# A change to a kernel

A Trainium2 kernel in Tile for eight cores. Each change is traced through the code before it is run; then its result is given, and at the end why.

## The inputs

From the reference program:

~~~python
kernel_name = 'mk_conv_attn_hybrid_d2_conv_nchw512_r4_6087c5'
~~~

The reference program's inputs, by name, type and shape, before any split over the cores:

~~~text
x: bfloat16 [32, 128, 32, 32]
L0_conv_gn_w: bfloat16 [128]
L0_conv_gn_b: bfloat16 [128]
L0_conv_qkv_w: bfloat16 [384, 128]
L0_conv_qkv_b: bfloat16 [384]
L0_conv_proj_w: bfloat16 [128, 128]
L0_conv_proj_b: bfloat16 [128]
L1_attn_in_proj_w: bfloat16 [384, 128]
L1_attn_in_proj_b: bfloat16 [384]
L1_attn_out_w: bfloat16 [128, 128]
L1_attn_out_b: bfloat16 [128]
L1_attn_ln1_g: bfloat16 [128]
L1_attn_ln1_b: bfloat16 [128]
L1_attn_w1: bfloat16 [512, 128]
L1_attn_b1: bfloat16 [512]
L1_attn_w2: bfloat16 [128, 512]
L1_attn_b2: bfloat16 [128]
L1_attn_ln2_g: bfloat16 [128]
L1_attn_ln2_b: bfloat16 [128]
L1_ffn_kernel: bfloat16 [128, 128]
L1_ffn_bias: bfloat16 [128]
L1_ffn_input_scale: bfloat16 [1]
L1_ffn_kernel_scale: bfloat16 [1]
L1_ffn_output_grad_scale: bfloat16 [1]
~~~

## The kernel

This version passes the check below.

~~~python
import numpy as np
import ml_dtypes
from concourse import mybir
import concourse.bass as bass
from concourse.kernels.custom_comms.mesh import tile_mesh_allgather_device
from concourse.libnrt import ArmIdentity, get_dma_mask_from_physical
F32 = mybir.dt.float32
BF = mybir.dt.bfloat16
U16 = mybir.dt.uint16
I32 = mybir.dt.int32
A = mybir.AluOpType
AF = mybir.ActivationFunctionType
ET = mybir.EngineType
AX = mybir.AxisListType
NB = 4
CH = 512
def input_shard_spec():
    return {"x": (("core_a", "core_b", "hbm"), None, None, None)}
GAP = 2
LIVE = 8
PACE = 3
HEAD = 18
LAM = 1.0
HOLD = 1200
ALT = 100
HALVED = set()
PIECES3 = [(NB - 1, 0, 512), (NB - 1, 512, 1024)]
WARM = (8, 2, 1, 2)
RC_MAX = 1e25
RC_MIN = 1e-25
def _const_arrays():
    bf = ml_dtypes.bfloat16
    ident = np.eye(128, dtype=np.float32)
    cen = ident - 1.0 / 128
    sel = np.zeros((128, 2, 32), np.float32)
    for s in range(2):
        sel[:, s, 16 * s:16 * s + 16] = 1.0 / 128
    sc = np.zeros((128, 8), np.float32)
    for g in range(8):
        sc[16 * g, g] = 1.0
    cb = np.concatenate([ident, cen, sel.reshape(128, 64), sc], axis=1).astype(bf)
    grp = np.kron(np.eye(32), np.full((4, 4), 0.25)).astype(np.float32)
    c = np.arange(128)
    me = (((c >> 4) & 1) == 0).astype(np.float32)
    cf = np.concatenate([grp, me[:, None], 1 - me[:, None]], axis=1).astype(np.float32)
    return cb, cf
class Model:
    def __init__(self):
        self.e = {"pe": 0.0, "act": 0.0, "dve": 0.0, "pool": 0.0}
        self.t = 0.0
        self.out = 0.0
        self.slots = {"G": [0.0] * 8}
        self.used = []
        self.pool = True
    def begin(self, t):
        self.t = self.out = t
        self.used = []
    def slot(self, kind):
        q = self.slots[kind]
        f = q.pop(0)
        f = f if f < 1e11 else self.e["pe"] + 900
        q.append(1e12)
        self.e["pe"] = max(self.e["pe"], f)
        self.used.append((kind, q, len(q) - 1))
    def pe(self, cost):
        self.e["pe"] = max(self.e["pe"], self.t) + cost
    def op(self, eng, cost, after="pe"):
        t0 = max(self.t, self.e["pe"] + 170) if after == "pe" else self.out
        self.e[eng] = max(self.e[eng], t0) + cost
        self.out = max(self.out, self.e[eng] + 60)
    def fin(self, eng, cost):
        return max(self.e[eng], max(self.t, self.e["pe"] + 170)) + cost
    def end(self):
        self.out = max(self.out, self.e["pe"])
        for k, q in self.slots.items():
            for i, v in enumerate(q):
                if v == 1e12:
                    q[i] = self.out
        return self.out
def kernel(tc, ins, outs):
    nc = tc.nc
    out = outs[0]
    PS = bass.MemoryType.PSUM
    arms = {ArmIdentity(k, n=128).logical: ArmIdentity(k, n=128) for k in range(128)}
    cb_np, cf_np = _const_arrays()
    cb_d = nc.inline_tensor(cb_np, name="cst_bf")
    cf_d = nc.inline_tensor(cf_np, name="cst_f")
    M = Model()
    from contextlib import ExitStack
    with ExitStack() as es:
        P = lambda name, bufs, **k: es.enter_context(tc.tile_pool(name=name, bufs=bufs, **k))
        wp = P("wp", 1)
        bigp = P("big", 3)
        sl = P("sl", 1)
        class Sel:
            def __init__(self, pool):
                self.pool = pool
            def tile(self, shape, dt, tag, name, **k):
                if not safe[0]:
                    return self.pool.tile(shape, dt, tag=tag, name=name, **k)
                tag = {"zsq1": "zsq", "zsq2": "zsq", "zsq3": "zsq", "zsq4": "zsq", "z2": "z", "z3": "z", "z4": "z",
                       "aT": "zsq", "y": "q", "qE512": "zsq", "Pn": "hh", "sd": "hh", "y2": "On", "t2": "u", "yq": "k", "qw512": "xh"}.get(tag, tag)
                return sl.tile(shape, dt, tag="s" + tag, name="s" + name)
        safe = [False]
        big = Sel(bigp)
        wk = Sel(P("wk", 2))
        sm = Sel(P("sm", 4))
        psG = P("psG", 8, space=PS)
        V, S, T, GP = nc.vector, nc.scalar, nc.tensor, nc.gpsimd
        def G(shape=(128, 512), dt=F32):
            M.slot("G")
            return psG.tile(list(shape), dt, tag="G", name="g")
        def mm(o, l, r, start=True, stop=True):
            n = 1
            for d in r.shape[1:]:
                n *= d
            M.pe(max(25, n * 0.515))
            T.matmul(o, l, r, start=start, stop=stop)
        def tr(o, i):
            M.pe(66)
            T.transpose(o, i, ident)
        def evac(o, p, bias=None, relu=False):
            n = 1
            for d in o.shape[1:]:
                n *= d
            ca, cd = 50 + .83 * n + (94 if bias is not None else 0), 64 + 1.04 * n + (60 if bias is not None else 0)
            if M.fin("act", ca) <= M.fin("dve", cd):
                M.op("act", ca)
                if bias is None:
                    S.copy(o, p)
                else:
                    S.activation(o, p, AF.Relu if relu else AF.Identity, bias=bias)
            else:
                M.op("dve", cd)
                if bias is None:
                    V.tensor_copy(o, p)
                elif relu:
                    V.tensor_scalar(o, p, bias, 0.0, A.add, A.max)
                else:
                    V.tensor_scalar(o, p, bias, None, A.add)
        def tt(o, a, b, op):
            w = o.shape[-1] / 512
            fp = max(M.e["pool"], M.out) + 50 + 1060 * w
            fd = max(M.e["dve"], M.out) + (1 + LAM) * (60 + 300 * w)
            if fp < fd and M.pool and not safe[0]:
                M.op("pool", 50 + 1060 * w, "out")
                GP.tensor_tensor(o, a, b, op)
            else:
                M.op("dve", 60 + 300 * w, "out")
                V.tensor_tensor(o, a, b, op)
        def evac_sq(z, zsq, p, bias):
            w = z.shape[-1] / 512
            cd, ca, cs, cp = 120 + 540 * w, 144 + 427 * w, 60 + 300 * w, 50 + 1060 * w
            d0, a0 = M.fin("dve", cd), M.fin("act", ca)
            z0 = min(a0, d0) + 60
            zc = ca if a0 <= d0 else cd
            both = max(a0, d0) + LAM * (ca + cd)
            sdve = max(M.e["dve"] if a0 <= d0 else d0, z0) + cs + LAM * (zc + cs)
            spool = max(M.e["pool"], z0) + cp + LAM * zc if M.pool else 1e15
            if safe[0] or both < min(sdve, spool):
                M.op("dve", cd)
                V.tensor_scalar(z, p, bias, None, A.add)
                M.op("act", ca)
                S.activation(zsq, p, AF.Square, bias=bias)
            else:
                evac(z, p, bias)
                if spool < sdve:
                    M.op("pool", cp, "out")
                    GP.tensor_tensor(zsq, z, z, A.mult)
                else:
                    M.op("dve", cs, "out")
                    V.tensor_tensor(zsq, z, z, A.mult)
        S.preload_act_table_set("natural_log_exp_and_others")
        xs = [wp.tile([128, 1024], BF, name=f"xs{b}") for b in range(NB)]
        cb = wp.tile([128, 328], BF, name="cb")
        cf = wp.tile([128, 130], F32, name="cf")
        wqkv = wp.tile([128, 3, 128], BF, name="wqkv")
        rowsg = wp.tile([32, 128], BF, name="rowsg")
        V.memset(rowsg[:], 0.0)
        rows0 = wp.tile([32, 128], BF, name="rows0")
        rows1 = wp.tile([32, 128], BF, name="rows1")
        V.memset(rows0[:], 0.0)
        V.memset(rows1[:], 0.0)
        wpr = wp.tile([128, 128], BF, name="wpr")
        xv = [ins["x"][b].rearrange("c h w -> c (h w)") for b in range(NB)]
        dm = wp.tile([128, 512], BF, name="dm")
        V.memset(dm[:], 0.0)
        nc.sync.dma_start(out=xs[0][:, 0:512], in_=xv[0][:, 0:512])
        nc.scalar.dma_start(out=xs[0][:, 512:1024], in_=xv[0][:, 512:1024])
        nc.sync.dma_start(out=wqkv[:], in_=ins["L0_conv_qkv_w"].rearrange("(t o) c -> o t c", t=3))
        nc.sync.dma_start(out=cf[:], in_=cf_d[:])
        nc.scalar.dma_start(out=cb[:], in_=cb_d[:])
        nc.gpsimd.dma_start(out=rowsg[0:1, :], in_=ins["L0_conv_gn_w"].rearrange("(t c) -> t c", t=1))
        nc.gpsimd.dma_start(out=rowsg[1:2, :], in_=ins["L0_conv_gn_b"].rearrange("(t c) -> t c", t=1))
        nc.sync.dma_start(out=wpr[:], in_=ins["L0_conv_proj_w"][:, :])
        ri = {"L0_conv_gn_w": 0, "L0_conv_gn_b": 1}
        def load_rows(tile, src, engs):
            r0 = 0
            for i, (nm, n) in enumerate(src):
                ri[nm] = r0
                engs[i % len(engs)].dma_start(out=tile[r0:r0 + n, :], in_=ins[nm].rearrange("(t c) -> t c", t=n))
                r0 += n
        load_rows(rows0, [("L0_conv_qkv_b", 3), ("L0_conv_proj_b", 1)], [nc.gpsimd])
        nc.sync.dma_start(out=xs[1][:], in_=xv[1])
        win = wp.tile([128, 3, 128], BF, name="win")
        wo = wp.tile([128, 128], BF, name="wo")
        w1 = wp.tile([128, 4, 128], BF, name="w1")
        w2 = wp.tile([128, 512], BF, name="w2")
        wf = wp.tile([128, 128], BF, name="wf")
        scb = wp.tile([128, 2], BF, name="scb")
        nc.sync.dma_start(out=win[:], in_=ins["L1_attn_in_proj_w"].rearrange("(t o) c -> o t c", t=3))
        load_rows(rows1, [("L1_attn_in_proj_b", 3), ("L1_attn_out_b", 1), ("L1_attn_ln1_g", 1), ("L1_attn_ln1_b", 1),
                          ("L1_attn_b1", 4), ("L1_attn_b2", 1), ("L1_attn_ln2_g", 1), ("L1_attn_ln2_b", 1), ("L1_ffn_bias", 1)],
                  [nc.gpsimd, nc.sync])
        nc.sync.dma_start(out=wo[:], in_=ins["L1_attn_out_w"][:, :])
        nc.sync.dma_start(out=w1[:], in_=ins["L1_attn_w1"].rearrange("(t o) c -> o t c", t=4))
        nc.sync.dma_start(out=w2[:], in_=ins["L1_attn_w2"][:, :])
        nc.sync.dma_start(out=wf[:], in_=ins["L1_ffn_kernel"][:, :])
        nc.gpsimd.dma_start(out=scb[:, 0:1], in_=ins["L1_ffn_input_scale"].rearrange("(a b) -> a b", a=1).to_broadcast([128, 1]))
        nc.gpsimd.dma_start(out=scb[:, 1:2], in_=ins["L1_ffn_kernel_scale"].rearrange("(a b) -> a b", a=1).to_broadcast([128, 1]))
        for b in range(2, NB):
            nc.sync.dma_start(out=xs[b][:], in_=xv[b])
        ident = cb[:, 0:128]
        cen = cb[:, 128:256]
        grp = cf[:, 0:128]
        me, mo = cf[:, 128:129], cf[:, 129:130]
        def sel(s):
            return cb[:, 256 + 32 * s:288 + 32 * s]
        ones = wp.tile([128, 1], BF, name="ones")
        V.memset(ones[:], 1.0)
        epsc = wp.tile([128, 1], F32, name="epsc")
        V.memset(epsc[:], 1e-5)
        sel8 = wp.tile([128, 8, 128], BF, name="sel8")
        rcall = wp.tile([128, 2 * NB, 36], F32, name="rcall")
        cols = {}
        def columns(rows, key):
            pc = G((128, 32), BF)
            tc.keep_in_program_order(T.transpose(pc[:], rows[:], cb[0:32, 0:32]))
            colb = wp.tile([128, 32], BF, name="colb" + key)
            colf = wp.tile([128, 32], F32, name="colf" + key)
            tc.keep_in_program_order(V.tensor_copy(colf[:], pc[:]))
            if key != "g":
                V.tensor_copy(colb[:], pc[:])
            cols[key] = (colb, colf)
        def ck(nm):
            return "g" if "_gn_" in nm else "0" if nm.startswith("L0") else "1"
        def cB(nm, k=0, n=1):
            return cols[ck(nm)][0][:, ri[nm] + k:ri[nm] + k + n]
        def cF(nm, k=0, n=1):
            return cols[ck(nm)][1][:, ri[nm] + k:ri[nm] + k + n]
        scale0 = 128.0 ** -0.5
        W = {}
        gnst = [None] * NB
        def gnstats(b):
            st = sm.tile([128, 12], F32, tag="st", name="st")
            V.bn_stats(st[:, 0:6], xs[b][:, 0:512])
            V.bn_stats(st[:, 6:12], xs[b][:, 512:1024])
            mv = sm.tile([128, 2], F32, tag="mv", name="mv")
            V.bn_aggr(mv[:], st[:])
            V.scalar_tensor_tensor(mv[:, 1:2], mv[:, 0:1], mv[:, 0:1], mv[:, 1:2], A.mult, A.add)
            M.op("dve", 1450, "out")
            gnst[b] = mv
        gnc = [None] * NB
        gpr = [None] * NB
        vts = [None] * NB
        pts = {}
        def gn(b):
            mv = gnst[b]
            pm = G((128, 2))
            mm(pm[:], grp, mv[:])
            gm = sm.tile([128, 2], F32, tag="gm", name="gm")
            V.tensor_copy(gm[:], pm[:])
            ng = sm.tile([128, 1], F32, tag="ng", name="ng")
            V.scalar_tensor_tensor(ng[:], gm[:, 0:1], gm[:, 0:1], gm[:, 1:2], A.mult, A.subtract)
            M.op("dve", 200)
            rl = sm.tile([128, 1], F32, tag="rl", name="rl")
            S.activation(rl[:], ng[:], AF.Ln, bias=epsc[:], scale=-1.0)
            S.activation(rl[:], rl[:], AF.Exp, scale=-0.5)
            M.op("act", 340, "out")
            gw = cF("L0_conv_gn_w")
            mw = sm.tile([128, 1], F32, tag="mw", name="mw")
            V.tensor_scalar(mw[:], gm[:, 0:1], gw, -1.0, A.mult, A.mult)
            bbb = sm.tile([128, 1], BF, tag="bbb", name="bbb")
            V.tensor_scalar(bbb[:], mw[:], rl[:], cF("L0_conv_gn_b"), A.mult, A.add)
            L = sm.tile([128, 128], BF, tag="L", name="L")
            V.tensor_scalar(L[:], W["g0f"][:], rl[:], gw, A.mult, A.mult)
            asc = sm.tile([128, 1], F32, tag="asc", name="asc")
            V.tensor_scalar(asc[:], rl[:], W["gws"][:], None, A.mult)
            M.op("dve", 800, "out")
            yield
            g = big.tile([128, 1024], BF, tag="gp", name="gp")
            ps = [G(), G()]
            pb = G((128, 2))
            mm(pb[:, 0:1], W["g0b"][:], bbb[:])
            mm(ps[0][:], L[:], xs[b][:, 0:512])
            mm(pb[:, 1:2], W["r0b"][:], bbb[:])
            mm(ps[1][:], L[:], xs[b][:, 512:1024])
            be = sm.tile([128, 1], F32, tag="be", name="be")
            V.tensor_scalar(be[:], pb[:, 0:1], W["bqk"][:], asc[:], A.add, A.mult)
            M.op("dve", 150)
            V.tensor_scalar(g[:, 0:512], ps[0][:], asc[:], be[:], A.mult, A.add)
            M.op("dve", 660)
            S.activation(g[:, 512:1024], ps[1][:], AF.Identity, bias=be[:], scale=asc[:])
            M.op("act", 660)
            c1 = sm.tile([128, 1], F32, tag="c1", name="c1")
            V.tensor_scalar(c1[:], pb[:, 1:2], W["c0"][:], None, A.add)
            M.op("dve", 130)
            gnc[b] = c1
            gpr[b] = g
            yield
            yield from gn_v(b, rl)
        def gn_v(b, rl):
            R = sm.tile([128, 128], BF, tag="R", name="R")
            V.tensor_scalar(R[:], W["r0f"][:], rl[:], cF("L0_conv_gn_w"), A.mult, A.mult)
            vt = big.tile([128, 8, 129], BF, tag="vt", name="vt")
            (V if safe[0] else GP).memset(vt[:, :, 128:129], 1.0)
            for h in range(2):
                p = G()
                for j in range(4):
                    m = h * 4 + j
                    mm(p[:, j * 128:(j + 1) * 128], xs[b][:, m * 128:(m + 1) * 128], R[:])
                evac(vt[:, h * 4:(h + 1) * 4, 0:128], p[:].rearrange("p (j c) -> p j c", j=4))
                if h == 0:
                    yield
            vts[b] = vt
        def start0():
            pin = tc.keep_in_program_order
            xb = xs[0]
            pd = G()
            def warm(k, n=512):
                for _ in range(k):
                    pin(T.matmul(pd[:, 0:n], dm[:, 0:128], dm[:, 0:n], start=True, stop=True))
            def pm(o, l, r):
                pin(T.matmul(o, l, r, start=True, stop=True))
            warm(WARM[0])
            st = sm.tile([128, 12], F32, tag="st", name="st")
            pin(V.bn_stats(st[:, 0:6], xb[:, 0:512]))
            pin(V.bn_stats(st[:, 6:12], xb[:, 512:1024]))
            mv = sm.tile([128, 2], F32, tag="mv", name="mv")
            pin(V.bn_aggr(mv[:], st[:]))
            pin(V.scalar_tensor_tensor(mv[:, 1:2], mv[:, 0:1], mv[:, 0:1], mv[:, 1:2], A.mult, A.add))
            pq = G((128, 128))
            pm(pq[:], wqkv[:, 0, :], wqkv[:, 1, :])
            g0f = wp.tile([128, 128], F32, name="g0f")
            g0b = wp.tile([128, 128], BF, name="g0b")
            pin(S.copy(g0f[:], pq[:]))
            pin(S.copy(g0b[:], pq[:]))
            warm(WARM[1], 256)
            pgr = G((128, 2))
            pm(pgr[:], grp, mv[:])
            columns(rowsg, "g")
            pt = G((128, 128), BF)
            pin(T.transpose(pt[:], wpr[:], ident))
            wprT = wp.tile([128, 128], BF, name="wprT")
            pin(S.copy(wprT[:], pt[:]))
            gm = sm.tile([128, 2], F32, tag="gm", name="gm")
            pin(V.tensor_copy(gm[:], pgr[:]))
            ng = sm.tile([128, 1], F32, tag="ng", name="ng")
            pin(V.scalar_tensor_tensor(ng[:], gm[:, 0:1], gm[:, 0:1], gm[:, 1:2], A.mult, A.subtract))
            rl = sm.tile([128, 1], F32, tag="rl", name="rl")
            pin(S.activation(rl[:], ng[:], AF.Ln, bias=epsc[:], scale=-1.0))
            pin(S.activation(rl[:], rl[:], AF.Exp, scale=-0.5))
            gw = cF("L0_conv_gn_w")
            mw = sm.tile([128, 1], F32, tag="mw", name="mw")
            pin(V.tensor_scalar(mw[:], gm[:, 0:1], gw, -1.0, A.mult, A.mult))
            gws = wp.tile([128, 1], F32, name="gws")
            pin(V.tensor_scalar(gws[:], gw, scale0, None, A.mult))
            columns(rows0, "0")
            pr = G((128, 128))
            pm(pr[:], wqkv[:, 2, :], wprT[:])
            pk = G((128, 2))
            pm(pk[:, 0:1], wqkv[:, 1, :], cB("L0_conv_qkv_b", 0))
            pm(pk[:, 1:2], wprT[:], cB("L0_conv_qkv_b", 2))
            bbb = sm.tile([128, 1], BF, tag="bbb", name="bbb")
            pin(S.activation(bbb[:], mw[:], AF.Identity, bias=cF("L0_conv_gn_b"), scale=rl[:]))
            L = sm.tile([128, 128], BF, tag="L", name="L")
            pin(V.tensor_scalar(L[:], g0f[:], rl[:], gw, A.mult, A.mult))
            asc = sm.tile([128, 1], F32, tag="asc", name="asc")
            pin(V.tensor_scalar(asc[:], rl[:], gws[:], None, A.mult))
            bqk = wp.tile([128, 1], F32, name="bqk")
            pin(V.tensor_copy(bqk[:], pk[:, 0:1]))
            warm(WARM[2], 256)
            pb = G((128, 2))
            ps = [G(), G()]
            pm(pb[:, 0:1], g0b[:], bbb[:])
            pm(ps[0][:], L[:], xb[:, 0:512])
            pm(ps[1][:], L[:], xb[:, 512:1024])
            be = sm.tile([128, 1], F32, tag="be", name="be")
            pin(V.tensor_scalar(be[:], pb[:, 0:1], bqk[:], asc[:], A.add, A.mult))
            g = big.tile([128, 1024], BF, tag="gp", name="gp")
            pin(V.tensor_scalar(g[:, 0:256], ps[0][:, 0:256], asc[:], be[:], A.mult, A.add))
            pin(S.activation(g[:, 256:512], ps[0][:, 256:512], AF.Identity, bias=be[:], scale=asc[:]))
            pin(V.tensor_scalar(g[:, 512:1024], ps[1][:], asc[:], be[:], A.mult, A.add))
            r0f = wp.tile([128, 128], F32, name="r0f")
            r0b = wp.tile([128, 128], BF, name="r0b")
            pin(S.copy(r0f[:], pr[:]))
            pin(S.copy(r0b[:], pr[:]))
            warm(WARM[3], 256)
            gpr[0] = g
            W.update(g0f=g0f, g0b=g0b, gws=gws, wprT=wprT, r0f=r0f, r0b=r0b, bqk=bqk)
            M.e.update(pe=6200.0, act=6500.0, dve=6900.0)
            return pb, pk, bbb, rl
        def start0_v(pb, pk, bbb, rl):
            mm(pb[:, 1:2], W["r0b"][:], bbb[:])
            c0 = wp.tile([128, 1], F32, name="c0")
            V.tensor_scalar(c0[:], pk[:, 1:2], cF("L0_conv_proj_b"), None, A.add)
            c1 = sm.tile([128, 1], F32, tag="c1", name="c1")
            V.tensor_scalar(c1[:], pb[:, 1:2], c0[:], None, A.add)
            M.op("dve", 260)
            W["c0"] = c0
            gnc[0] = c1
            yield from gn_v(0, rl)
        def score0(b, c):
            PT = big.tile([128, 8, 512], BF, tag="PT", name="PT", bufs=3)
            pts[b, c] = PT
            if safe[0]:
                for n in range(4):
                    n0 = c * 512 + n * 128
                    ph = [G(), G()]
                    mx = sm.tile([128, 2], F32, tag="mx0", name="mx0")
                    for h in range(2):
                        mm(ph[h][:], gpr[b][:, n0:n0 + 128], xs[b][:, h * 512:(h + 1) * 512])
                        V.tensor_reduce(mx[:, h:h + 1], ph[h][:], op=A.max, axis=AX.X)
                    V.tensor_scalar(mx[:, 0:1], mx[:, 0:1], mx[:, 1:2], -1.0, A.max, A.mult)
                    Pn = wk.tile([128, 1024], BF, tag="Pn", name="Pn")
                    for h in range(2):
                        S.activation(Pn[:, h * 512:(h + 1) * 512], ph[h][:], AF.Exp, bias=mx[:, 0:1])
                    p = G((128, 8, 128), BF)
                    for m in range(8):
                        tr(p[:, m, :], Pn[:, m * 128:(m + 1) * 128])
                    V.tensor_copy(PT[:, :, n * 128:(n + 1) * 128], p[:])
                return
            for m in range(0, 8, 2):
                for h in range(2):
                    p = G()
                    mm(p[:], xs[b][:, (m + h) * 128:(m + h + 1) * 128], gpr[b][:, c * 512:(c + 1) * 512])
                    S.activation(PT[:, m + h, :], p[:], AF.Exp)
                    M.op("act", 478)
                yield
        def prep():
            GP.tensor_copy(sel8[:], cb[:, 320:328].unsqueeze(2).to_broadcast([128, 8, 128]))
            M.op("pool", 1000, "out")
            columns(rows1, "1")
            pw = G((128, 384), BF)
            for t in range(3):
                tr(pw[:, t * 128:(t + 1) * 128], win[:, t, :])
            winT = wp.tile([128, 384], BF, name="winT")
            evac(winT[:], pw[:])
            yield
            pw = G((128, 384))
            mm(pw[:], cen, winT[:])
            wq = wp.tile([128, 128], BF, name="wq")
            V.tensor_scalar(wq[:], pw[:, 0:128], 0.25, None, A.mult)
            wkv = wp.tile([128, 256], BF, name="wkv")
            evac(wkv[:], pw[:, 128:384])
            bq = wp.tile([128, 1], F32, name="bq")
            V.tensor_scalar(bq[:], cF("L1_attn_in_proj_b", 0), 0.25, None, A.mult)
            M.op("dve", 300, "out")
            yield
            pw = G((128, 512), BF)
            for t in range(4):
                tr(pw[:, t * 128:(t + 1) * 128], w1[:, t, :])
            w1T = wp.tile([128, 512], BF, name="w1T")
            evac(w1T[:], pw[:])
            pw = G((128, 128))
            mm(pw[:], wo[:], cen)
            cwo = wp.tile([128, 128], BF, name="cwo")
            evac(cwo[:], pw[:])
            yield
            w1g = wp.tile([128, 512], BF, name="w1g")
            V.tensor_scalar(w1g[:], w1T[:], cF("L1_attn_ln1_g"), None, A.mult)
            pw = G((128, 4))
            for t in range(4):
                mm(pw[:, t:t + 1], w1T[:, t * 128:(t + 1) * 128], cB("L1_attn_ln1_b"))
            b1e = wp.tile([128, 4], F32, name="b1e")
            V.tensor_tensor(b1e[:], pw[:], cF("L1_attn_b1", 0, 4), A.add)
            tmp = sm.tile([128, 1], BF, tag="tmpb", name="tmpb")
            V.tensor_scalar(tmp[:], cF("L1_attn_b2"), cF("L1_attn_ln1_b"), None, A.add)
            pw = G((128, 4))
            mm(pw[:, 0:1], cen, cB("L1_attn_out_b"), True, False)
            mm(pw[:, 0:1], cwo[:], cB("L1_attn_in_proj_b", 2), False, True)
            mm(pw[:, 1:2], cen, tmp[:])
            mm(pw[:, 2:3], cen, cB("L1_attn_ln2_b"))
            cz = wp.tile([128, 3], F32, name="cz")
            V.tensor_copy(cz[:], pw[:, 0:3])
            M.op("dve", 600)
            yield
            pw = G()
            for t in range(4):
                mm(pw[:, t * 128:(t + 1) * 128], w2[:, t * 128:(t + 1) * 128], cen)
            cw2 = wp.tile([128, 512], BF, name="cw2")
            evac(cw2[:], pw[:])
            cg1 = wp.tile([128, 128], BF, name="cg1")
            V.tensor_scalar(cg1[:], cen, cF("L1_attn_ln1_g"), None, A.mult)
            bfin = wp.tile([128, 1], F32, name="bfin")
            V.tensor_scalar(bfin[:], cF("L1_ffn_bias"), cF("L1_attn_ln2_b"), None, A.add)
            M.op("dve", 300)
            yield
            sc = wp.tile([128, 2], F32, name="sc")
            V.tensor_copy(sc[:], scb[:])
            s2 = wp.tile([128, 2], F32, name="s2")
            V.tensor_tensor(s2[:, 0:1], sc[:, 0:1], sc[:, 0:1], A.mult)
            V.tensor_scalar(s2[:, 1:2], s2[:, 0:1], 1e-5, None, A.mult)
            sin = wp.tile([128, 1], F32, name="sin")
            V.scalar_tensor_tensor(sin[:], sc[:, 0:1], -1.0, sc[:, 0:1], A.mult, A.max)
            isk = wp.tile([128, 1], F32, name="isk")
            V.reciprocal(isk[:], sc[:, 1:2])
            ky = wp.tile([128, 128], BF, name="ky")
            V.tensor_scalar(ky[:], wf[:], isk[:], None, A.mult)
            kq = wp.tile([128, 128], BF, name="kq")
            quant(kq[:], ky[:], [128, 128])
            kqs = wp.tile([128, 128], BF, name="kqs")
            V.tensor_scalar(kqs[:], kq[:], sin[:], sc[:, 1:2], A.mult, A.mult)
            M.op("dve", 1000, "out")
            W.update(wq=wq, wk=wkv[:, 0:128], wv=wkv[:, 128:256], bq=bq, cwo=cwo, cz=cz, w1g=w1g, b1e=b1e,
                     cw2=cw2, cg1=cg1, g2=cF("L1_attn_ln2_g"), bfin=bfin, s2=s2, kq=kqs)
        def quant(o, y, shape):
            E = wk.tile(shape, BF, tag="qE" + str(shape[1]), name="qE")
            V.tensor_scalar(E[:].bitcast(U16), y.bitcast(U16), 0x7F80, None, A.bitwise_and)
            V.tensor_scalar(E[:], E[:], 2.0 ** -6, 24.0, A.max, A.mult)
            M.op("dve", 410, "out")
            w_ = wk.tile(shape, BF, tag="qw" + str(shape[1]), name="qw")
            tt(w_[:], y, E[:], A.add)
            tt(w_[:], w_[:], E[:], A.subtract)
            V.tensor_scalar(o, w_[:], 448.0, -448.0, A.min, A.max)
            M.op("dve", 205, "out")
        def ln_apply(o, z, zsq, eps=None, scl=1.0, g=None):
            n = z.shape[-1]
            pv = G((128, 64))
            for s in range(2):
                for j in range(4):
                    c = (j * 128 + s * 64) if n == 512 else j * 64
                    M.pe(10)
                    T.matmul(pv[32 * j:32 * j + 32, :], sel(s), zsq[:, c:c + 64], start=s == 0, stop=s == 1)
            rs = sm.tile([128, 64], F32, tag="rs", name="rs")
            S.activation(rs[:], pv[:], AF.Ln, bias=epsc[:] if eps is None else eps, scale=scl)
            M.op("act", 200)
            rb = sm.tile([128, 64], BF, tag="rb", name="rb")
            S.activation(rb[:], rs[:], AF.Exp, scale=-0.5)
            M.op("act", 105, "out")
            yield
            pbc = G((128, n))
            for q in range(n // 64):
                mm(pbc[:, q * 64:(q + 1) * 64], sel8[:, q * 512 // n, :], rb[:])
            w = n / 512
            fa = M.fin("dve", 70 + 535 * w)
            fc = M.fin("act", 50 + 428 * w) + 60
            fb = min(max(M.e["dve"], fc) + 60 + 300 * w, max(M.e["pool"], fc) + 50 + 1060 * w)
            if fb + ALT < fa and not safe[0]:
                rbc = wk.tile([128, n], BF, tag="rbc", name="rbc")
                if g is None:
                    S.copy(rbc[:], pbc[:])
                else:
                    S.activation(rbc[:], pbc[:], AF.Copy, scale=g)
                M.op("act", 50 + 428 * w + (0 if g is None else 94))
                tt(o, z, rbc[:], A.mult)
            elif g is None:
                V.tensor_tensor(o, pbc[:], z, A.mult)
                M.op("dve", 70 + 535 * w)
            else:
                V.scalar_tensor_tensor(o, pbc[:], g, z, A.mult, A.mult)
                M.op("dve", 70 + 535 * w)
            yield
        def av0(b, c, On, rc0):
            for h in range(2):
                p = G((128, 2, 129))
                for jj in range(2):
                    n = h * 2 + jj
                    for m in range(8):
                        mm(p[:, jj, :], pts[b, c][:, m, n * 128:(n + 1) * 128], vts[b][:, m, :], m == 0, m == 7)
                rc = rc0[:, h * 2:h * 2 + 2].unsqueeze(2)
                V.reciprocal(rc, p[:, :, 128:129])
                V.tensor_tensor(On[:, h * 2:h * 2 + 2, :], p[:, :, 0:128], rc.to_broadcast([128, 2, 128]), A.mult)
                M.op("dve", 420)
                yield
        osb = [wp.tile([128, 1024], BF, name=f"osb{b}") for b in range(NB)]
        v1s = [wp.tile([128, 4, 8, 17], BF, name=f"v1_{i}") for i in range(4)]
        for v1 in v1s:
            GP.memset(v1[:, :, :, 16:17], 1.0)
        def stageC(b, c):
            tk = slice(c * CH, (c + 1) * CH)
            rc0 = rcall[:, b * 2 + c, :]
            yield from score0(b, c)
            On = wk.tile([128, 4, 128], BF, tag="On", name="On")
            yield from av0(b, c, On, rc0)
            t = wk.tile([128, CH], BF, tag="t", name="t", bufs=LIVE)
            p = G()
            on_pe = M.e["dve"] - M.e["act"] > 500
            if on_pe:
                mm(p[:], ident, xs[b][:, tk], True, False)
            for j in range(4):
                mm(p[:, j * 128:(j + 1) * 128], On[:, j, :], ident, j == 0 and not on_pe, j == 3)
            if on_pe:
                S.activation(t[:], p[:], AF.Identity, bias=gnc[b][:])
                M.op("act", 571)
            else:
                V.scalar_tensor_tensor(t[:], p[:], gnc[b][:], xs[b][:, tk], A.add, A.add)
                M.op("dve", 660)
            yield
            p = G()
            mm(p[:], cen, t[:])
            zsq = wk.tile([128, CH], BF, tag="zsq1", name="zsq")
            S.activation(zsq[:], p[:], AF.Square)
            M.op("act", 478)
            u = wk.tile([128, CH], BF, tag="u", name="u", bufs=4)
            yield
            yield from ln_apply(u[:], t[:], zsq)
            q = wk.tile([128, CH], BF, tag="q", name="q")
            p = G()
            mm(p[:], W["wq"][:], u[:])
            evac(q[:], p[:], W["bq"][:])
            k = wk.tile([128, CH], BF, tag="k", name="k")
            p = G()
            mm(p[:], W["wk"], u[:])
            evac(k[:], p[:])
            q2 = wk.tile([128, 2, CH], BF, tag="q2", name="q2")
            V.tensor_scalar(q2[:, 0, :], q[:], me, None, A.mult)
            V.tensor_scalar(q2[:, 1, :], q[:], mo, None, A.mult)
            M.op("dve", 460, "out")
            yield
            if safe[0]:
                v1 = wk.tile([128, 4, 8, 17], BF, tag="v1", name="v1")
                V.memset(v1[:, :, :, 16:17], 1.0)
            else:
                v1 = v1s[(b * 2 + c) % 4]
            p = G()
            for j in range(4):
                mm(p[:, j * 128:(j + 1) * 128], u[:, j * 128:(j + 1) * 128], W["wv"])
            evac(v1[:, :, :, 0:16], p[:].rearrange("p (b h d) -> p b h d", b=4, h=8))
            yield
            pe = wk.tile([128, 4, 256], BF, tag="pe", name="pe")
            if safe[0]:
                for r in range(4):
                    p = G((128, 256))
                    for bl in range(4):
                        for w in range(4):
                            t0 = bl * 128 + w * 32
                            for j in range(2):
                                c0_ = bl * 64 + j * 32
                                T.matmul(p[32 * w:32 * w + 32, c0_:c0_ + 32], q2[32 * r:32 * r + 32, j, t0:t0 + 32],
                                         k[32 * r:32 * r + 32, t0:t0 + 32], start=True, stop=True)
                    sv = p[:].rearrange("p (g k) -> p g k", g=8)
                    mx = sm.tile([128, 8, 1], F32, tag="mx1", name="mx1")
                    V.tensor_reduce(mx[:, :, 0], sv, op=A.max, axis=AX.X)
                    d = wk.tile([128, 8, 32], F32, tag="sd", name="sd")
                    V.tensor_tensor(d[:], sv, mx[:].to_broadcast([128, 8, 32]), A.subtract)
                    eb = wk.tile([128, 256], BF, tag="eb", name="eb")
                    S.activation(eb[:], d[:].rearrange("p g k -> p (g k)"), AF.Exp)
                    V.transpose(pe[:, r, :], eb[:])
            for rp in range(0 if safe[0] else 2):
                ph = [G((128, 256)), G((128, 256))]
                for bl in range(4):
                    for w in range(4):
                        for rr in range(2):
                            r = rp * 2 + rr
                            t0 = bl * 128 + w * 32
                            M.pe(8)
                            T.matmul(ph[rr][32 * w:32 * w + 32, bl * 64:bl * 64 + 64].rearrange("p (j q) -> p j q", j=2),
                                     k[32 * r:32 * r + 32, t0:t0 + 32], q2[32 * r:32 * r + 32, :, t0:t0 + 32],
                                     start=True, stop=True)
                for rr in range(2):
                    S.activation(pe[:, rp * 2 + rr, :], ph[rr][:], AF.Exp)
                    M.op("act", 265)
                yield
            at = wk.tile([128, 4, 128], BF, tag="at", name="at")
            for wpi in range(2):
                ph = [G((128, 8, 17)), G((128, 8, 17))]
                for h in range(8):
                    for bl in range(4):
                        for ww in range(2):
                            w = wpi * 2 + ww
                            q0 = bl * 64 + (h % 2) * 32
                            M.pe(5)
                            T.matmul(ph[ww][32 * bl:32 * bl + 32, h, :], pe[32 * w:32 * w + 32, h // 2, q0:q0 + 32],
                                     v1[32 * w:32 * w + 32, bl, h, :], start=True, stop=True)
                for ww in range(2):
                    w = wpi * 2 + ww
                    rc = rc0[:, 4 + 8 * w:12 + 8 * w].unsqueeze(2)
                    V.reciprocal(rc, ph[ww][:, :, 16:17])
                    V.tensor_tensor(at[:, w, :].rearrange("p (h d) -> p h d", h=8), ph[ww][:, :, 0:16],
                                    rc.to_broadcast([128, 8, 16]), A.mult)
                    M.op("dve", 310)
                yield
            p = G((128, 4, 128), BF)
            for w in range(4):
                tr(p[:, w, :], at[:, w, :])
            aT = wk.tile([128, CH], BF, tag="aT", name="aT")
            ao, ai = aT[:].rearrange("p (b w q) -> p w b q", b=4, w=4), p[:].rearrange("p w (b q) -> p w b q", b=4)
            if M.fin("act", 478) + ALT < M.fin("dve", 335):
                S.copy(ao, ai)
                M.op("act", 478)
            else:
                V.tensor_copy(ao, ai)
                M.op("dve", 335)
            yield
            if (b, c) in HALVED and not safe[0]:
                mid[b, c] = (u, aT, t)
            else:
                yield from tail(b, c, u, aT, t, 0, CH)
        mid = {}
        def tail(b, c, u, aT, t, lo, n):
            tk = slice(c * CH + lo, c * CH + lo + n)
            us, ts = u[:, lo:lo + n], t[:, lo:lo + n]
            h = "" if n == CH else "h"
            def tl(tag, bufs=2):
                return wk.tile([128, n], BF, tag=tag + h, name=tag, **({"bufs": bufs} if n == CH else {}))
            p = G((128, n))
            mm(p[:], cen, us, True, False)
            mm(p[:], W["cwo"][:], aT[:, lo:lo + n], False, True)
            z, zsq = tl("z2"), tl("zsq2")
            evac_sq(z[:], zsq[:], p[:], W["cz"][:, 0:1])
            xh = tl("xh", 3)
            yield
            yield from ln_apply(xh[:], z[:], zsq)
            hh = wk.tile([128, 4, n], BF, tag="hh" + h, name="hh")
            for f in range(4):
                p = G((128, n))
                mm(p[:], W["w1g"][:, f * 128:(f + 1) * 128], xh[:])
                evac(hh[:, f, :], p[:], W["b1e"][:, f:f + 1], True)
                if f % 2:
                    yield
            p = G((128, n))
            mm(p[:], W["cg1"][:], xh[:], True, False)
            for f in range(4):
                mm(p[:], W["cw2"][:, f * 128:(f + 1) * 128], hh[:, f, :], False, f == 3)
            z, zsq = tl("z3"), tl("zsq3")
            evac_sq(z[:], zsq[:], p[:], W["cz"][:, 1:2])
            y2 = tl("y2")
            yield
            yield from ln_apply(y2[:], z[:], zsq, g=W["g2"])
            t2 = tl("t2", 3)
            M.begin(M.t)
            tt(t2[:], y2[:], ts, A.add)
            yield
            p = G((128, n))
            mm(p[:], cen, t2[:])
            z, zsq = tl("z4"), tl("zsq4")
            evac_sq(z[:], zsq[:], p[:], W["cz"][:, 2:3])
            y = tl("y")
            yield
            yield from ln_apply(y[:], z[:], zsq, eps=W["s2"][:, 1:2], scl=W["s2"][:, 0:1])
            yq = tl("yq")
            M.begin(M.t)
            quant(yq[:], y[:], [128, n])
            yield
            p = G((128, n))
            mm(p[:], W["kq"][:], yq[:])
            V.scalar_tensor_tensor(osb[b][:, tk], p[:], W["bfin"][:], t2[:], A.add, A.add)
            M.op("dve", 120 + 540 * n / 512)
        recv = [nc.dram_tensor(f"recv{b}", [7, 128, 1024], BF) for b in range(NB)]
        sall = [nc.dram_tensor(f"sall{b}", [8, 128, 1024], BF) for b in range(NB)]
        recv_s = wp.tile([128, 7, 512], BF, name="recv_s")
        def rv(b, q, lo, hi):
            q = slice(0, 7) if q is None else q - 1
            return recv_s[:, q, lo - 512:hi - 512] if b == NB - 1 and lo >= 512 else recv[b][q, :, lo:hi]
        fmine = wp.tile([128, 16], BF, name="fmine")
        fall = wp.tile([128, 8, 16], BF, name="fall")
        fi = wp.tile([1, 1], I32, name="fi")
        pieces = [(b, 0, 1024) for b in range(NB - 2)] + [(NB - 2, 0, 512), (NB - 2, 512, 1024)] + PIECES3
        with tc.collective(replica_groups=[list(range(8))], shared_outs=[r[:] for r in recv] + [recv_s[:], fall[:]], sems=len(pieces) + 1) as cc:
            def send(i):
                b, lo, hi = pieces[i]
                for arm in tc.SwitchCoreId([ET.Pool, ET.SP], n=128):
                    r = arm.logical % 8
                    if r:
                        dst = arms[arm.logical - r]
                        cc.remote_dma(rv(b, r, lo, hi), osb[b][:, lo:hi], remote_sem=cc.sems[i], pid=dst.pa.pnc,
                                      routing_id=arm.pa.rid, dma_engine_mask=get_dma_mask_from_physical(arm.pa.phys, dst.pa.phys))
                    else:
                        if i == 0:
                            cc.wait_entry_barrier(synchronizes=[])
                        n = sum(bin(get_dma_mask_from_physical(arms[arm.logical + q].pa.phys, arm.pa.phys)).count("1") for q in range(1, 8))
                        ov = lambda q: out[4 * q + b].rearrange("c h w -> c (h w)")[:, lo:hi]
                        nc.sync.dma_start(out=ov(0), in_=osb[b][:, lo:hi])
                        cc.wait_inc(cc.sems[i], n, acquire=[rv(b, None, lo, hi)])
                        src = rv(b, None, lo, hi)
                        if src.tensor.name != recv_s[:].tensor.name:
                            src = src.rearrange("q c f -> c q f")
                        nc.sync.dma_start(out=out.rearrange("(q b) c h w -> b c q (h w)", b=NB)[b, :, 1:8, lo:hi], in_=src)
            flags = {}
            def flag():
                f = wp.tile([128, 2], F32, name="fl")
                V.tensor_reduce(f[:, 0:1], rcall[:], op=A.max, axis=AX.XY)
                V.tensor_reduce(f[:, 1:2], rcall[:], op=A.min, axis=AX.XY)
                V.tensor_scalar(f[:, 0:1], f[:, 0:1], RC_MAX, None, A.is_gt)
                V.tensor_scalar(f[:, 1:2], f[:, 1:2], RC_MIN, None, A.is_lt)
                V.tensor_tensor(fmine[:], f[:, 0:1].to_broadcast([128, 16]), f[:, 1:2].to_broadcast([128, 16]), A.max)
                M.op("dve", 1200, "out")
                cc.remote_dma_broadcast_einops(fall[:], fmine[:], remote_sem=cc.sems[len(pieces)], repeat="R p f -> S p R f")
            def flag_in():
                cc.wait_inc(cc.sems[len(pieces)], 16, acquire=[fall[:]])
                p = G((1, 128))
                mm(p[:], ones[:], fall[:].rearrange("p r f -> p (r f)"))
                fm = wp.tile([1, 1], F32, name="fm")
                V.tensor_reduce(fm[:], p[:], op=A.max, axis=AX.X)
                V.tensor_copy(fi[:], fm[:])
                M.op("dve", 300)
            class Job:
                def __init__(self, kind, b, c, gen, kind0="G"):
                    self.kind, self.b, self.c, self.gen = kind, b, c, gen
                    self.ready, self.idx, self.need = 0.0, 0, kind0
            sent = 0
            fin = set()
            queue = []
            def flush(now):
                while queue and queue[0][1] + HOLD < now:
                    send(queue.pop(0)[0])
            def step(j):
                nonlocal sent
                M.begin(j.ready)
                try:
                    j.need = next(j.gen) or "G"
                    j.idx += 1
                    j.ready = M.end()
                    return True
                except StopIteration:
                    M.end()
                    j.idx = 10 ** 6
                    if j.kind == "C" and (j.b, j.c) in mid:
                        for lo in (0, 256):
                            x = Job("T", j.b, j.c, tail(j.b, j.c, *mid[j.b, j.c], lo, 256))
                            x.ready, x.idx, x.lo = M.out, HEAD, lo
                            cj.append(x)
                        cj.remove(j)
                        j.kind = "H"
                    if j.kind in "CT":
                        for x in range(4 if j.kind == "C" else 2):
                            fin.add((j.b, j.c * 4 + x + (j.lo // 128 if j.kind == "T" else 0)))
                        while sent < len(pieces):
                            b, lo, hi = pieces[sent]
                            if all((b, x) in fin for x in range(lo // 128, hi // 128)):
                                queue.append((sent, M.out))
                                sent += 1
                            else:
                                break
                    return False
            M.begin(0.0)
            s0v = start0()
            M.end()
            g0 = Job("N", 0, 0, start0_v(*s0v))
            cj = [Job("C", b, c, stageC(b, c)) for b in range(NB) for c in range(2)]
            for j in cj:
                j.ready = M.e["pe"]
            step(cj[0])
            while step(g0):
                pass
            pj = Job("P", 0, 0, prep())
            pj.ready = M.e["pe"]
            gj = {b: Job("N", b, 0, gn(b)) for b in range(1, NB)}
            stats = [1]
            gdone = {0}
            pdone = False
            while any(j.idx < 10 ** 6 for j in cj):
                cand = []
                nlive = sum(0 < j.idx < 10 ** 6 for j in cj)
                for i, j in enumerate(cj):
                    if j.idx >= 10 ** 6:
                        continue
                    if j.b not in gdone:
                        continue
                    if j.idx == 0 and (nlive >= LIVE or (i >= 3 and cj[i - 3].idx < 6)):
                        continue
                    if i and j.kind == "C" and cj[i - 1].idx < j.idx + GAP:
                        continue
                    if j.kind == "T" and any(x.kind == "C" and x.idx < j.idx + GAP for x in cj):
                        continue
                    if j.idx >= 8 and not pdone:
                        continue
                    cand.append((min(i, 7) * PACE + j.idx, j))
                for b, j in gj.items():
                    if j.idx < 10 ** 6 and b < stats[0] and b - 1 in gdone and cj[2 * b - 2].idx >= 1:
                        cand.append((2 * b * PACE - 6 + j.idx, j))
                if not pdone and cj[0].idx >= 2:
                    cand.append((2 + j.idx, pj))
                def start(j):
                    return max(j.ready, M.e["pe"], M.slots[j.need][0])
                s0 = min(start(j) for _, j in cand)
                pri, j = min((x for x in cand if start(x[1]) <= s0 + 150), key=lambda x: x[0])
                M.pool = sum(x.idx < 10 ** 6 for x in cj) > 2
                while stats[0] < NB and cj[0].idx >= 2 and gj[stats[0]].b <= len(gdone):
                    b = stats[0]
                    M.begin(M.e["pe"])
                    gnstats(b)
                    gj[b].ready = M.end()
                    stats[0] += 1
                flush(M.e["pe"])
                alive = step(j)
                if j.kind in "CTH" and not flags and all(x.idx >= 16 for x in cj):
                    flags[0] = True
                    M.begin(j.ready)
                    flag()
                    M.end()
                if all(x.idx == 10 ** 6 for x in cj):
                    flush(1e12)
                if j.kind in "CTH" and len(flags) == 1 and cj[-1].idx >= 27:
                    flags[1] = True
                    M.begin(j.ready)
                    flag_in()
                    M.end()
                if not alive and j.kind == "N":
                    gdone.add(j.b)
                if not alive and j.kind == "P":
                    pdone = True
        bad = nc.values_load(fi[0:1, 0:1], engines=[ET.PE, ET.Activation, ET.DVE, ET.Pool, ET.SP], min_val=0, max_val=128,
                             skip_runtime_bounds_check_because="only compared with zero")
        with tc.If(bad > 0):
            safe[0] = True
            for b in range(NB):
                M.begin(0.0)
                gnstats(b)
                for _ in gn(b):
                    pass
                for c in range(2):
                    for _ in stageC(b, c):
                        pass
                tile_mesh_allgather_device(tc, sall[b][:], osb[b][:], "R p f -> S R p f", replica_groups=[list(range(8))])
                for q in range(8):
                    nc.scalar.dma_start(out=out[4 * q + b].rearrange("c h w -> c (h w)"), in_=sall[b][q])
~~~

## The check

Each version is built for the chip and then run in the instruction-level simulator with its race detector on. The run must end, and the outputs must be finite and agree with the reference within bounds. A version can fail by a data race, a semaphore race, a deadlock, NaN or inf, wrong values, a read of memory that it has not written, or a refusal by the build. The simulator fills memory that was never written with NaN and refuses most reads of bytes that still belong to an earlier tile. Tile gives a tile its slot at its first write; tiles of one tag take their slots in the order in which the code first writes them, while other ready work may be reordered; a deadlock over slots is found when the kernel is built. The race detector takes semaphore waits and drains, with what follows from them, as order. Queue order serves between TensorE's matmuls and transposes, except in the row-tile case below; on another engine it does not order a compute instruction's write after an earlier compute instruction's read, whatever the distance. It also counts as data races, when nothing orders them, two engines on one PSUM bank and 32-partition quadrant, reads included; two matmuls from different row tiles of one tiling mode into one bank and quadrant; and two Pool instructions in which different Q7 cores both read or both write the same 16 partitions, the cores being counted from each operand's start partition. A wait on an engine's compute instruction covers its earlier compute instructions. Most reads of SBUF or PSUM bytes last written under another tensor's name are refused, padding included.

## Change 1, to the kernel above

~~~diff
--- before.py
+++ after.py
@@ -25,7 +25,7 @@
 ALT = 100
 HALVED = set()
 PIECES3 = [(NB - 1, 0, 512), (NB - 1, 512, 1024)]
-WARM = (8, 2, 1, 2)
+WARM = (8, 2, 0, 0)
 RC_MAX = 1e25
 RC_MIN = 1e-25
 def _const_arrays():
@@ -175,22 +175,19 @@
         cb = wp.tile([128, 328], BF, name="cb")
         cf = wp.tile([128, 130], F32, name="cf")
         wqkv = wp.tile([128, 3, 128], BF, name="wqkv")
-        rowsg = wp.tile([32, 128], BF, name="rowsg")
-        V.memset(rowsg[:], 0.0)
-        rows0 = wp.tile([32, 128], BF, name="rows0")
-        rows1 = wp.tile([32, 128], BF, name="rows1")
-        V.memset(rows0[:], 0.0)
-        V.memset(rows1[:], 0.0)
+        rowsg = wp.tile([2, 128], BF, name="rowsg")
+        dm = wp.tile([128, 512], BF, name="dm")
+        tc.keep_in_program_order(V.memset(dm[:], 0.0))
+        rows0 = wp.tile([4, 128], BF, name="rows0")
+        rows1 = wp.tile([14, 128], BF, name="rows1")
         wpr = wp.tile([128, 128], BF, name="wpr")
         xv = [ins["x"][b].rearrange("c h w -> c (h w)") for b in range(NB)]
-        dm = wp.tile([128, 512], BF, name="dm")
-        V.memset(dm[:], 0.0)
         nc.sync.dma_start(out=xs[0][:, 0:512], in_=xv[0][:, 0:512])
         nc.scalar.dma_start(out=xs[0][:, 512:1024], in_=xv[0][:, 512:1024])
         nc.sync.dma_start(out=wqkv[:], in_=ins["L0_conv_qkv_w"].rearrange("(t o) c -> o t c", t=3))
         nc.sync.dma_start(out=cf[:], in_=cf_d[:])
         nc.scalar.dma_start(out=cb[:], in_=cb_d[:])
-        nc.gpsimd.dma_start(out=rowsg[0:1, :], in_=ins["L0_conv_gn_w"].rearrange("(t c) -> t c", t=1))
+        tc.keep_in_program_order(nc.gpsimd.dma_start(out=rowsg[0:1, :], in_=ins["L0_conv_gn_w"].rearrange("(t c) -> t c", t=1)))
         nc.gpsimd.dma_start(out=rowsg[1:2, :], in_=ins["L0_conv_gn_b"].rearrange("(t c) -> t c", t=1))
         nc.sync.dma_start(out=wpr[:], in_=ins["L0_conv_proj_w"][:, :])
         ri = {"L0_conv_gn_w": 0, "L0_conv_gn_b": 1}
@@ -234,10 +231,11 @@
         rcall = wp.tile([128, 2 * NB, 36], F32, name="rcall")
         cols = {}
         def columns(rows, key):
-            pc = G((128, 32), BF)
-            tc.keep_in_program_order(T.transpose(pc[:], rows[:], cb[0:32, 0:32]))
-            colb = wp.tile([128, 32], BF, name="colb" + key)
-            colf = wp.tile([128, 32], F32, name="colf" + key)
+            n = rows.shape[0]
+            pc = G((128, n), BF)
+            tc.keep_in_program_order(T.transpose(pc[:], rows[:], cb[0:n, 0:n]))
+            colb = wp.tile([128, n], BF, name="colb" + key)
+            colf = wp.tile([128, n], F32, name="colf" + key)
             tc.keep_in_program_order(V.tensor_copy(colf[:], pc[:]))
             if key != "g":
                 V.tensor_copy(colb[:], pc[:])
@@ -253,7 +251,7 @@
         gnst = [None] * NB
         def gnstats(b):
             st = sm.tile([128, 12], F32, tag="st", name="st")
-            V.bn_stats(st[:, 0:6], xs[b][:, 0:512])
+            tc.keep_in_program_order(V.bn_stats(st[:, 0:6], xs[b][:, 0:512]))
             V.bn_stats(st[:, 6:12], xs[b][:, 512:1024])
             mv = sm.tile([128, 2], F32, tag="mv", name="mv")
             V.bn_aggr(mv[:], st[:])
@@ -345,18 +343,18 @@
             g0b = wp.tile([128, 128], BF, name="g0b")
             pin(S.copy(g0f[:], pq[:]))
             pin(S.copy(g0b[:], pq[:]))
-            warm(WARM[1], 256)
             pgr = G((128, 2))
             pm(pgr[:], grp, mv[:])
+            gm = sm.tile([128, 2], F32, tag="gm", name="gm")
+            pin(V.tensor_copy(gm[:], pgr[:]))
+            ng = sm.tile([128, 1], F32, tag="ng", name="ng")
+            pin(V.scalar_tensor_tensor(ng[:], gm[:, 0:1], gm[:, 0:1], gm[:, 1:2], A.mult, A.subtract))
             columns(rowsg, "g")
+            warm(WARM[1], 256)
             pt = G((128, 128), BF)
             pin(T.transpose(pt[:], wpr[:], ident))
             wprT = wp.tile([128, 128], BF, name="wprT")
             pin(S.copy(wprT[:], pt[:]))
-            gm = sm.tile([128, 2], F32, tag="gm", name="gm")
-            pin(V.tensor_copy(gm[:], pgr[:]))
-            ng = sm.tile([128, 1], F32, tag="ng", name="ng")
-            pin(V.scalar_tensor_tensor(ng[:], gm[:, 0:1], gm[:, 0:1], gm[:, 1:2], A.mult, A.subtract))
             rl = sm.tile([128, 1], F32, tag="rl", name="rl")
             pin(S.activation(rl[:], ng[:], AF.Ln, bias=epsc[:], scale=-1.0))
             pin(S.activation(rl[:], rl[:], AF.Exp, scale=-0.5))
@@ -381,16 +379,17 @@
             pin(V.tensor_copy(bqk[:], pk[:, 0:1]))
             warm(WARM[2], 256)
             pb = G((128, 2))
-            ps = [G(), G()]
+            ps = [G((128, 256)), G((128, 256)), G()]
             pm(pb[:, 0:1], g0b[:], bbb[:])
-            pm(ps[0][:], L[:], xb[:, 0:512])
-            pm(ps[1][:], L[:], xb[:, 512:1024])
+            pm(ps[0][:], L[:], xb[:, 0:256])
+            pm(ps[1][:], L[:], xb[:, 256:512])
+            pm(ps[2][:], L[:], xb[:, 512:1024])
             be = sm.tile([128, 1], F32, tag="be", name="be")
             pin(V.tensor_scalar(be[:], pb[:, 0:1], bqk[:], asc[:], A.add, A.mult))
             g = big.tile([128, 1024], BF, tag="gp", name="gp")
-            pin(V.tensor_scalar(g[:, 0:256], ps[0][:, 0:256], asc[:], be[:], A.mult, A.add))
-            pin(S.activation(g[:, 256:512], ps[0][:, 256:512], AF.Identity, bias=be[:], scale=asc[:]))
-            pin(V.tensor_scalar(g[:, 512:1024], ps[1][:], asc[:], be[:], A.mult, A.add))
+            pin(V.tensor_scalar(g[:, 0:256], ps[0][:], asc[:], be[:], A.mult, A.add))
+            pin(S.activation(g[:, 256:512], ps[1][:], AF.Identity, bias=be[:], scale=asc[:]))
+            pin(V.tensor_scalar(g[:, 512:1024], ps[2][:], asc[:], be[:], A.mult, A.add))
             r0f = wp.tile([128, 128], F32, name="r0f")
             r0b = wp.tile([128, 128], BF, name="r0b")
             pin(S.copy(r0f[:], pr[:]))
~~~

### Trace

1. The hunks, in order.
 - `WARM`: `(8, 2, 1, 2)` becomes `(8, 2, 0, 0)`. This touches the dummy matmuls into `pd`.
 - Setup: `rowsg`, `rows0`, `rows1` shrink from 32 rows to 2, 4 and 14. Their three memsets go, the `dm` memset moves up and is pinned, and one Pool DMA is pinned.
 - `columns`: the width becomes `n = rows.shape[0]`, which alters `pc`, the identity slice, `colb` and `colf`.
 - `gnstats`: the first `bn_stats` is pinned.
 - `start0`, middle: `gm` and `ng` move ahead of `columns(rowsg, "g")`, and the second warm-up moves after it.
 - `start0`, end: `ps` becomes three tiles, two of (128, 256) and one of (128, 512).

2. Are all row bytes written, now that no memset fills them?
 - `rowsg`: `rowsg[0:1, :]` and `rowsg[1:2, :]` cover 2 of 2 rows.
 - `rows0`: `load_rows` gives `qkv_b` r0=0, n=3 and `proj_b` r0=3, n=1, so 4 of 4.
 - `rows1`: 3+1+1+1+4+1+1+1+1 = 14. The starts are 0, 3, 4, 5, 6, 10, 11, 12, 13, and the last write is `[13:14]`.
 - `rows[:]` in the transpose therefore reads only DMA-written bytes. The memset was also the first half of a write-after-write with the DMAs. With it gone, only the DMA-to-TensorE order remains, which Tile generates from its access tracking.

3. Do the column indices stay within the narrower tiles?
 - Key "g": `cF("L0_conv_gn_w")` is column 0 and `gn_b` is column 1, of 2.
 - Key "0": `cB("L0_conv_qkv_b", 0)`, `cB(..., 2)` and `cF("L0_conv_proj_b")` are columns 0, 2 and 3, of 4.
 - Key "1": `cF("L1_attn_b1", 0, 4)` is 6:10, `L1_attn_ln2_b` is 12, `L1_ffn_bias` is 13, of 14.
 - `colb` of key "g" is never written. `cB` is called only with qkv, in_proj, ln1_b, out_b and ln2_b names, none containing `_gn_`, so it is not read.

4. Is the narrow transpose legal? `pc` is (128, n) BF, the input is [n, 128], and the identity is `cb[0:n, 0:n]`.
 - The contraction is n by n and gives [128, n].
 - The Trainium skill's PSUM page says a transpose of 2-byte elements writes pairs as 4-byte words, and an odd count zeroes the half-word after the end. The counts 2, 4 and 14 are even, unit step, from the bank's start, so each element lands at its own address.
 - `colf` then reads bf16 from PSUM and writes fp32 to SBUF. The inputs start at partition 0. Values equal those of the old first n columns.

5. `dm`: who writes it before the first warm matmul? `tc.keep_in_program_order(V.memset(dm[:], 0.0))` fills all 512 columns, and `warm` reads `dm[:, 0:128]` and `dm[:, 0:n]`. The data dependence is the same as before, and the pin adds order only.

6. Can the new pins close a cycle? A pin follows code order, and slots are also first written in code order, so the question is whether code order alone ever runs out of slots.
 - PSUM tag "G" has 8 slots. First writes in `start0` are pd, pq, pgr, pc(g), pt, pc(0), pr, pk: 8 slots with no wait.
 - `pb` is the ninth. By then pq (read by the two copies), pgr (by `gm`), pc(g), pt and `pd` have all had their last access earlier in code. `warm(0)` runs no trip, so `pd` ends with the second warm-up.
 - `ps[0]`, `ps[1]`, `ps[2]` take three more, with pc(0) also done after its two copies. Live at the peak: pr, pk, pb, ps0, ps1, ps2, which is 6 of 8.
 - Afterwards pk and pb wait for `start0_v`. `step(cj[0])` in between needs two slots, each drained by an Exp. No cycle forms.

7. The moved `gm` and `ng`: `pm(pgr[:], grp, mv[:])` precedes them, and `gm` waits on that matmul alone. The transpose of `rowsg` waits on DMAs only, so VectorE copying `gm` before `colf` blocks nobody that it needs. `rl` still follows `ng`. The `sm` tags keep four slots and their allocation order per tag. This closes on the dependence chain.

8. The pin in `gnstats`: calls come at b = 1, 2, 3 in the loop, and again inside `tc.If(bad > 0)`.
 - In the loop, `bn_stats` needs `xs[b]` from the SP queue and an "st" slot. The tag has 4 slots and 1+3 tiles, so no slot wait arises. `columns(rows1, "1")` pinned nearby needs DMAs, a transpose and a free "G" slot.
 - Inside the `If`, any chained predecessor lies earlier in code, so the order points backwards. How the builder records a pin across a block is not printed.

9. Three `ps` banks. Formerly VectorE read `ps[0][:, 0:256]` and ScalarE read `ps[0][:, 256:512]`, one bank. Now they read `ps[0][:]` and `ps[1][:]`, and PSUM tiles are padded to a bank, so the two engines work on different banks and no collision arises. The matmuls cover `xb` columns 0:256, 256:512, 512:1024, and `g` is written at the same three ranges. Each matmul has start=True in its own bank.

10. `pd`'s earlier release: could a later matmul race with the warm writes? `pd` has no reader, so its slot passes TensorE to TensorE. Warm matmuls use all 128 rows. The full-height `pb`/`ps` matmuls are served by queue order. If pc(0), with 4 rows, took that slot, the tiling modes differ, but three slots are still untouched then. Which free slot is chosen is not printed, so this stays a small doubt.

11. Does the extra `G` shift the cost model and so the emitted order? `M.slot` pops 12 rather than 11, and all 8 entries become 1e12 either way. `M.e.update(pe=6200.0, ...)` overwrites the engine times, and `M.end()` sets every slot to 6200. Later job order is unchanged.

12. Weighing: every removed memset is covered by full DMA writes, indices fit, and slots suffice. The riskiest new access is the read of `rows[:]` without the memset, closed by `load_rows` filling exactly 4 and 14 rows. Residual risk is the pin within the `If`. The forecast is that the version passes.

Verdict before the run: it passes the check (chance of passing: 86 in 100).

### Result

The version passed the check.

## Why change 1 passed

A near version produced NaN or inf:

~~~text
concourse.bass_interp.WorkerFailure: Worker process crashed during simulation: 1 (exit code 1), 2 (exit code 1), 3 (exit code 1), 4 (exit code 1), 5 (exit code 1), 6 (exit code 1), 7 (exit code 1), 8 (exit code 1)
Worker 1 raised bass_rust.NonfiniteError: g_309 has 128 nan elements, 6.666666666666667%
(The other workers' errors are in this exception's `raised`, and on stderr.)
~~~

From that version to this one:

~~~diff
--- before.py
+++ after.py
@@ -180,5 +180,5 @@
         tc.keep_in_program_order(V.memset(dm[:], 0.0))
         rows0 = wp.tile([4, 128], BF, name="rows0")
-        rows1 = wp.tile([15, 128], BF, name="rows1")
+        rows1 = wp.tile([14, 128], BF, name="rows1")
         wpr = wp.tile([128, 128], BF, name="wpr")
         xv = [ins["x"][b].rearrange("c h w -> c (h w)") for b in range(NB)]
~~~

The easiest place to break was the loss of `V.memset(rows1[:], 0.0)`. After it, `T.transpose(pc[:], rows[:], cb[0:n, 0:n])` reads every row of the tile, so each row must have a DMA behind it.

The list given to `load_rows` for `rows1` has counts 3, 1, 1, 1, 4, 1, 1, 1, 1. These sum to 14, with the last write on row 13, and `rows1 = wp.tile([14, 128], BF, name="rows1")` has exactly those rows.

The near version differs only in declaring 15 rows. Row 14 then had no writer, and the simulator fills unwritten memory with NaN. The message reports 128 NaN elements at 6.67%, which is one part in 15: a [128, 15] tile holds 1920 elements, and 128 of them are one column. That matches the transposed `pc` of `columns(rows1, "1")`, so `g_309` is that tile: no other tile named `g` has 1920 elements.

In the kernel before the change, the memset of the 32-row tile covered the spare rows. `rowsg` (2 rows, two DMAs) and `rows0` (3 + 1 in 4 rows) fit as well, and all column indices stay below 2, 4 and 14. The deciding rule, that the simulator fills never-written memory with NaN, comes from the check's description, and the message shows that NaN here.

On a chip. No chip run of this version is shown, and a pass in the simulator leaves that open.

The trace in hindsight. The forecast was right. Step 2 decided it by summing the row counts to 14 against the declared 14; steps 3 and 4 supported it.

Step 11 holds. Counted through `start0`, the calls are pd, pq, pgr, two `pc`, pt, pr, pk, pb and then two or three `ps`: 11 before and 12 after, and all 8 entries are replaced either way.

Step 8 left the pin inside `tc.If` to unprinted builder behaviour, and step 10 left the slot choice open. The pass shows that the build accepts the pin and that the detector reports no race over `pd`'s slot in this schedule.

To carry over. When a memset is removed and a tile is cut to its loaded rows, sum the rows that the DMAs write and compare with the declared rows that a whole-tile read takes in; one spare row is enough to fail the check, here with NaN.
